# A change to a kernel

A Trainium2 kernel in raw Bass. Each change is traced through the code before it is run; then its result is given, and at the end why.

## The inputs

From the reference program:

~~~python
kernel_name = 'mk_audio_tower_d2_tok_audfeat512_r4_db443b'
~~~

The reference program's inputs, by name, type and shape:

~~~text
x: float32 [8, 4096, 128]
L0_tok_W: float32 [1, 128]
L0_tok_b: float32 [1]
L0_attn_ln_w: float32 [128]
L0_attn_Wc: float32 [128, 64]
L0_attn_Wqkv: float32 [64, 384]
L0_attn_Wreso: float32 [64, 16]
L0_attn_qn_w: float32 [32]
L0_attn_kn_w: float32 [32]
L0_attn_Wg: float32 [64, 128]
L0_attn_head_decay: float32 [4]
L0_attn_temperature: float32 [1]
L0_attn_Wp: float32 [128, 128]
L0_attn_mem_w: float32 [128]
L0_ffn_Wr: float32 [128, 8]
L0_ffn_br: float32 [8]
L0_ffn_W1: float32 [8, 128, 512]
L0_ffn_b1: float32 [8, 512]
L0_ffn_W2: float32 [8, 512, 128]
L0_ffn_b2: float32 [8, 128]
L1_attn_video_embeds: float32 [128, 64, 128]
L1_attn_Wq: float32 [128, 128]
L1_attn_bq: float32 [128]
L1_attn_Wk: float32 [128, 128]
L1_attn_bk: float32 [128]
L1_attn_Wv: float32 [128, 128]
L1_attn_bv: float32 [128]
L1_attn_Wo: float32 [128, 128]
L1_attn_bo: float32 [128]
L1_ffn_router_w: float32 [128, 8]
L1_ffn_w1: float32 [8, 128, 512]
L1_ffn_b1: float32 [8, 512]
L1_ffn_w2: float32 [8, 512, 128]
L1_ffn_b2: float32 [8, 128]
L1_ffn_gamma: float32 [8, 128]
L1_ffn_beta: float32 [8, 128]
~~~

## The kernel

This version passes the check below. Parts that the changes do not touch are left out, as marked.

~~~python
from contextlib import ExitStack
import numpy as np
import concourse.bass as bass
from concourse import mybir
F32 = mybir.dt.float32
F32R = mybir.dt.float32r
BF16 = mybir.dt.bfloat16
I32 = mybir.dt.int32
U32 = mybir.dt.uint32
ALU = mybir.AluOpType
ACT = mybir.ActivationFunctionType
X = mybir.AxisListType.X
ds = bass.ds
P = 128
B, S, D = 8, 4096, 128
BLOCK, TOP = 128, 16
L = S // BLOCK * TOP
N = B * L
G = N // P
# ... lines 20 to 23 left out
E, F = 8, 512
FC = F // P
VID, FR, H1, DH1 = 128, 64, 2, 64
KEYS = VID * FR
KC = 512
VC = KC // FR
NKC = KEYS // KC
# ... lines 31 to 37 stand in the diff
def shape_constants():
    p = np.arange(P)
    block = np.zeros((P, H0, V1))
    for h in range(H0):
        block[h * DH0:(h + 1) * DH0, h] = 1.0
    pos = np.arange(TB)[None, :] * P + p[:, None]
    inv = (1.0 / np.float32(10000.0) ** (np.arange(0, DH0, 2, dtype=np.float32) / DH0)).astype(np.float32)
    ang = pos[..., None].astype(np.float32) * inv
    e = np.arange(E)
    def row(v):
        return np.broadcast_to(np.asarray(v, np.float64).reshape(1, -1), (P, np.size(v)))
    cols = {
        "ident": np.eye(P),
        "causal": (p[None, :] >= p[:, None]) * 1.0,
        "before": (p[:, None] < p[None, :]) * 1.0,
        "headblock": block.reshape(P, -1),
        "cos": np.concatenate([np.cos(ang), np.cos(ang)], -1).reshape(P, -1),
        "sin": np.concatenate([-np.sin(ang), np.sin(ang)], -1).reshape(P, -1),
# ... lines 56 to 62 stand in the diff
        "lane": row(np.arange(P)),
        "token1": np.arange(G)[None, :] * P + p[:, None] + 1.0,
        "spare": (np.arange(SLOT_TILES[2])[None, :] % E) * P + p[:, None],
    }
    at, off = {}, 0
    for k, v in cols.items():
        at[k] = slice(off, off + v.shape[1])
# ... lines 70 to 72 left out
class Steps:
    def __init__(self, engine, semaphore):
        self.engine, self.semaphore, self.base, self.k = engine, semaphore, 0, 0
    def mark(self, instruction):
        instruction.then_inc(self.semaphore, 1)
        self.k += 1
    def wait(self):
        self.engine.wait_ge(self.semaphore, self.base + self.k)
    def wait_apart(self, mark):
        self.wait()
        self.engine.memset(mark, 0.0)
    def then(self, instruction):
        self.mark(instruction)
        self.wait()
    def turn(self, i, per):
        self.outer, self.per = self.base + self.k, per
        self.base, self.k = self.outer + i * per, 0
    def end(self, turns):
        assert self.k == self.per, (self.k, self.per)
        self.base, self.k = self.outer + turns * self.per, 0
class Kept:
    def __init__(self, nc, ctx, has):
        def sb(n, s, d=F32):
            return ctx.enter_context(nc.sbuf_tensor(n, s, d))
# ... lines 97 to 100 left out
        self.values = sb("values", [P, H1, KEYS // P, DH1])
# ... lines 102 to 108 left out
        self.result_dram = {k: nc.dram_tensor(f"result{k}", [SPARE + k * N, D], F32).ap() for k in SLOT_TILES}
    def const(self, name):
        return self.consts[:, AT[name]]
# ... lines 112 to 121 left out
def clear_semaphores(nc, first, last):
    with nc.Block() as block:
        @block.gpsimd
        def _(pool):
            pool.sem_clear(range(first.num, last.num + 1))
class LayerNorm:
    def __init__(self, nc, ctx, phase, scale=1.0, eps=LN_EPS):
        sb, _, sem = allocators(nc, ctx, phase)
        self.scale, self.eps = scale, eps
        self.stats, self.mv = sb("stats", [P, G, 6]), sb("mv", [P, G, 2])
        self.square, self.root = sb("square", [P, G]), sb("root", [P, G])
        self.steps, self.square_ready, self.root_ready = sem("norm_steps"), sem("square_ready"), sem("root_ready")
    def roots(self, pool, K):
        for b in range(B):
            part = slice(b * TB, (b + 1) * TB)
            pool.wait_ge(self.square_ready, b + 1)
            inverse_root(pool, K, self.root[:, part], self.square[:, part]).then_inc(self.root_ready, 1)
    def batches(self, dve, hidden, rows, ready, ring=B, used=None, after=None):
        for b in range(B + 1):
            if b < B:
                for g in range(b * TB, (b + 1) * TB):
                    dve.bn_stats(self.stats[:, g, :], hidden[:, g, :]).then_inc(self.steps, 1)
            if b > 0:
                dve.wait_ge(self.root_ready, b)
                if used and b > ring:
                    dve.wait_ge(used, b - ring)
                for g in range((b - 1) * TB, b * TB):
                    ins = dve.tensor_scalar(rows[:, g % (ring * TB), 0:D], hidden[:, g, :], self.mv[:, g, 0:1], self.root[:, g:g + 1],
                                            ALU.subtract, ALU.mult)
                ins.then_inc(ready, 1)
            if b < B:
                dve.wait_ge(self.steps, b * 2 * TB + TB)
                for g in range(b * TB, (b + 1) * TB):
                    dve.bn_aggr(self.mv[:, g, :], self.stats[:, g, :]).then_inc(self.steps, 1)
                dve.wait_ge(self.steps, (b + 1) * 2 * TB)
                part = slice(b * TB, (b + 1) * TB)
                dve.tensor_scalar(self.square[:, part], self.mv[:, part, 1], self.scale, self.eps, ALU.mult, ALU.add).then_inc(self.square_ready, 1)
            if after:
                after(b)
def select_and_project(nc, a, K):
    with ExitStack() as ctx:
        sb, ps, sem = allocators(nc, ctx, "select")
# ... lines 164 to 173 left out
        rows = sb("rows", [P, 2, TOP], U32)
# ... lines 175 to 197 left out
        ident = K.const("ident")
        per_token = [P, 2 * CT, D]
        with nc.Block() as block:
# ... lines 201 to 280 left out
            def _(act):
# ... lines 282 to 307 left out
                def chunk(c, s, ahead):
# ... lines 309 to 312 left out
                    for h in range(H1):
                        act.wait_ge(keys_ready, c * H1 + h + 1)
                        act.activation(K.keys[:, ds(c * KC + h * KEYS, KC)], psK[:, h, :], ACT.Identity,
                                       bias=bk2[:, h:h + 1]).then_inc(key_highs, 1)
# ... lines 317 to 346 left out
def retention(nc, a, K):
    with ExitStack() as ctx:
        sb, _, sem = allocators(nc, ctx, "retention")
        qk = sb("qk", [P, G, 2 * D])
        params = sb("params", [P, G, H0, 4])
        square = sb("square", [P, B * TB * 2 * H0])
# ... lines 353 to 366 left out
        rows_in = [sem(f"values_gates_in{i}") for i in range(2)]
# ... lines 368 to 375 left out
        ident = K.const("ident")
# ... lines 377 to 443 left out
                        steps.then(dve.tensor_tensor(cld[:, 0].rearrange("p (i h) -> p i h", i=TB), K.const("steps")[:, :, None].to_broadcast([P, TB, H0]),
                                                     rate[:, 0:1, :].to_broadcast([P, TB, H0]), ALU.mult))
# ... lines 446 to 511 left out
                    def turn_rows(b):
                        pe.wait_ge(xn_ready, b + 1)
                        if b > 1:
                            pe.wait_ge(xnT_copied, b - 1)
                        for i in range(TB):
                            mm = pe.transpose(psT[:, b % 2, i * P:(i + 1) * P], rows[:, (b % RING) * TB + i, :], ident)
                        mm.then_inc(xnT_ready, 1)
# ... lines 519 to 546 left out
        with ExitStack() as inner:
# ... lines 548 to 560 left out
            ms, root = sb2("ms", [P, 2, 2]), sb2("root", [P, 2, 2])
# ... lines 562 to 571 left out
            with nc.Block() as block:
# ... lines 573 to 580 left out
                def _(pool):
# ... lines 582 to 601 left out
                    def add_rows(p):
                        pool.wait_ge(y_read, p + 1)
                        rows = K.hidden[:, tile_of(p, 0):tile_of(p, 2), :]
# ... lines 605 to 647 left out
                def _(dve):
# ... lines 649 to 685 left out
                    def divide(p):
# ... lines 687 to 694 left out
                        dve.tensor_tensor(o[:].rearrange("p t (h d) -> p t h d", h=H0), acc[:, :, :, 0:DH0],
                                          den[:, 1, :, :, None].to_broadcast([P, 2, H0, DH0]), ALU.mult).then_inc(o_done, 1)
# ... lines 697 to 702 left out
                    def mask(p):
# ... lines 704 to 706 left out
                        dve.tensor_tensor(probs[:, p % 2], psS[:, :, 0:2 * P].rearrange("p h (t l) -> p h t l", t=2),
                                          K.const("causal")[:, None, None, :].to_broadcast([P, H0, 2, P]), ALU.mult).then_inc(probs_ready, 1)
                    def keep_states(b):
# ... lines 710 to 712 left out
                        dve.tensor_tensor(states[:], psW[:, 0:(TB - 1) * H0 * V1].rearrange("p (c n) -> p c n", c=TB - 1),
                                          K.const("headblock")[:, None, :].to_broadcast([P, TB - 1, H0 * V1]), ALU.mult).then_inc(states_ready, 1)
                    def finish(p):
                        dve.wait_ge(y_ready, p + 1)
                        dve.wait_ge(gr_ready, p + 1)
                        dve.tensor_tensor(gr[:, p % 2].rearrange("p t d -> p (t d)"), psO[:, 1], gr[:, p % 2].rearrange("p t d -> p (t d)"), ALU.mult).then_inc(y_read, 1)
# ... lines 719 to 811 left out
                            turn_o(k - 3)
        clear_semaphores(nc, s_const, norm.root_ready)
def route_and_mix(nc, a, K, top, out=None):
    last = top == 2
    if last:
# ... lines 817 to 823 stand in the diff
        sb, ps, sem = allocators(nc, ctx, phase)
        ident = K.const("ident")
        w1 = sb("w1", [P, E, F])
        w2 = sb("w2", [P, E, FC, D])
        b1 = sb("b1", [P, FC, E])
# ... lines 829 to 835 stand in the diff
        weights_landed = 16 * ((2 if last else 0) + 3 + FC)
        with ExitStack() as inner:
            sbr, psr, _ = allocators(nc, inner, phase + "route")
            norm = LayerNorm(nc, inner, phase + "norm")
            normed = sbr("normed", [P, G, width])
            router = sbr("router", [P, E])
            router_bias = sbr("router_bias", [P, E])
            normT = sbr("normT", [P, 2, L])
            logits = sbr("logits", [P, G, E])
            picked = [sbr(f"picked{k}", [P, G, E]) for k in range(top)]
            work, equal = sbr("work", [P, G, E]), sbr("equal", [P, G, E])
            peak = sbr("peak", [P, 2, G])
# ... lines 848 to 859 stand in the diff
            tile_of, lane_of = sbr("tile_of", [P, top * G]), sbr("lane_of", [P, top * G])
            lane_hot, tile_token = sbr("lane_hot", [P, HOTS, PART, P], F32R), sbr("tile_token", [P, HOTS, PART, tiles], F32R)
            token1, filled = sbr("token1", [P, tiles]), sbr("filled", [P, tiles])
            psT = psr("psT", [P, 2, L])
            psR = psr("psR", [P, 512])
            psC, psN = psr("psC", [P, 512]), psr("psN", [P, 512])
# ... lines 866 to 872 left out
            with nc.Block() as block:
                @block.sync
                def _(sp):
                    sp.dma_start(router[:], a[names["router"]]).then_inc(router_in, 16)
                    if last:
                        sp.dma_start(gamma[:].rearrange("p e d -> p (e d)"), everywhere(a["L1_ffn_gamma"].rearrange("e d -> (e d)"), E * D)).then_inc(weights_in, 16)
                        sp.dma_start(beta[:].rearrange("p e d -> p (e d)"), everywhere(a["L1_ffn_beta"].rearrange("e d -> (e d)"), E * D)).then_inc(weights_in, 16)
                    else:
                        sp.dma_start(router_bias[:], everywhere(a["L0_ffn_br"], E)).then_inc(router_in, 16)
                    sp.dma_start(w1[:], a[names["w1"]].rearrange("e d f -> d e f")).then_inc(weights_in, 16)
                    sp.dma_start(w2[:], a[names["w2"]].rearrange("e (c p) d -> p e c d", p=P)).then_inc(weights_in, 16)
                    sp.dma_start(b2[:].rearrange("p e d -> p (e d)"), everywhere(a[names["b2"]].rearrange("e d -> (e d)"), E * D)).then_inc(weights_in, 16)
# ... lines 885 to 890 left out
                    for q in range(4):
                        part = slice(q * (G // 4), (q + 1) * (G // 4))
                        sp.wait_ge(norm_ready, 2 * (q + 1))
                        sp.dma_start(table[:, part, :], normed[:, part, :]).then_inc(table_out, 16)
                    sp.wait_ge(table_out, 64)
                @block.scalar
                def _(act):
                    act.nop().then_inc(normT_copied, 2)
                    for b in range(B):
                        act.wait_ge(normT_ready, b + 1)
                        act.wait_ge(logits_ready, b + 1)
                        act.activation(normT[:, b % 2, :], psT[:, b % 2, :], ACT.Copy).then_inc(normT_copied, 1)
# ... lines 903 to 909 left out
                def _(pe):
                    pe.wait_ge(router_in, 16 if last else 32)
                    pe.nop().then_inc(logits_ready, 2)
                    def turn_rows(b):
                        pe.wait_ge(norm_ready, b + 1)
                        pe.wait_ge(normT_copied, b + 1)
                        for i in range(TB):
                            mm = pe.transpose(psT[:, b % 2, i * P:(i + 1) * P], normed[:, b * TB + i, 0:D], ident)
                        mm.then_inc(normT_ready, 1)
                    def rate(b):
                        pe.wait_ge(normT_copied, b + 3)
                        for i in range(TB):
                            g = b * TB + i
                            mm = pe.matmul(psR[:, g * E:(g + 1) * E], normT[:, b % 2, i * P:(i + 1) * P], router[:], start=True, stop=True,
                                           skip_group_check=True)
# ... lines 925 to 947 left out
                def _(dve):
# ... lines 949 to 952 left out
                    steps.mark(dve.tensor_copy(before[:], K.const("before")))
                    steps.mark(dve.memset(all_ones[:], 1.0))
                    norm.batches(dve, K.hidden, normed, norm_ready)
                    dve.wait_ge(router_in, 16 if last else 32)
# ... lines 957 to 971 left out
                    if last:
                        dve.tensor_tensor(picks[:], picked[0][:], picked[1][:], ALU.add).then_inc(picks_ready, 1)
                        dve.tensor_tensor(share[:, 0, :], peak[:, 1, :], peak[:, 0, :], ALU.subtract).then_inc(peaks_apart, 1)
                        dve.wait_ge(gates_exped, 1)
                        steps.then(dve.tensor_scalar(place[:], share[:, 1, :], 1.0, None, ALU.add))
                        steps.then(dve.reciprocal(share[:, 0, :], place[:]))
                        steps.then(dve.tensor_tensor(share[:, 1, :], share[:, 1, :], share[:, 0, :], ALU.mult))
                        dve.tensor_copy(normed[:, :, D], share[:, 0, :]).then_inc(shares_kept, 1)
                        dve.tensor_tensor(normed[:, :, D + 1], share[:, 1, :], share[:, 0, :], ALU.subtract).then_inc(shares_kept, 1)
# ... lines 981 to 994 stand in the diff
                        steps.then(dve.tensor_tensor(equal[:], picked[k][:], work[:], ALU.mult))
                        steps.then(dve.tensor_reduce(place[:], equal[:], X, ALU.add))
                        steps.then(dve.tensor_copy(slots[:, k * G:(k + 1) * G], place[:]))
                    steps.mark(dve.tensor_scalar(digits[:, 0, :], slots[:], 7, None, ALU.logical_shift_right))
                    steps.then(dve.tensor_scalar(digits[:, 1, :], slots[:], P - 1, None, ALU.bitwise_and))
                    steps.mark(dve.tensor_copy(tile_of[:], digits[:, 0, :]))
                    steps.then(dve.tensor_copy(lane_of[:], digits[:, 1, :]))
                    for i in range(parts):
                        if i >= HOTS:
                            dve.wait_ge(hots_used, i - HOTS + 1)
                        for j in range(PART):
                            c = i * PART + j
                            dve.tensor_scalar(tile_token[:, i % HOTS, j, :], K.const("lane")[:, 0:tiles], tile_of[:, c:c + 1],
# ... lines 1008 to 1015 stand in the diff
                    spare = K.const("spare")[:, 0:tiles]
                    dve.wait_ge(hots_used, parts)
                    steps.then(dve.tensor_copy(token1[:], psI[:, 0, 0:tiles]))
                    if last:
                        steps.mark(dve.tensor_scalar(second[:], psI[:, 1, 0:tiles], 1.0, None, ALU.min))
                        steps.then(dve.tensor_tensor(token1[:], psI[:, 1, 0:tiles], token1[:], ALU.add))
                    steps.mark(dve.tensor_scalar(source[:], token1[:], -1.0, 0.0, ALU.add, ALU.max))
                    steps.then(dve.tensor_scalar(filled[:], token1[:], 1.0, None, ALU.min))
                    if last:
                        steps.then(dve.scalar_tensor_tensor(token1[:], second[:], float(N), token1[:], ALU.mult, ALU.add))
                    steps.then(dve.scalar_tensor_tensor(token1[:], token1[:], float(SPARE - 1), spare, ALU.add, ALU.subtract))
                    steps.then(dve.tensor_tensor(token1[:], token1[:], filled[:], ALU.mult))
                    steps.then(dve.tensor_tensor(target[:], token1[:], spare, ALU.add))
        with ExitStack() as inner:
# ... lines 1030 to 1059 stand in the diff
                    def gather(t):
                        pool.indirect_dma_start(rows[:, t % RING, :], None, K.normed_dram[top],
                                                bass.IndirectOffsetOnAxis(ap=source[:, t:t + 1], axis=0)).then_inc(rows_in[t % RING], 16)
                    for t in range(RING):
                        gather(t)
                    for t in range(tiles):
                        pool.wait_ge(result_ready, t + 1)
                        if t + RING < tiles:
                            gather(t + RING)
# ... lines 1069 to 1202 stand in the diff
            back_in, added, stored = [sem(f"back_in{q}") for q in range(4)], sem("added"), sem("stored")
            QT = G // 4
            with nc.Block() as block:
                @block.sync
                def _(sp):
                    for q in range(4):
                        part = slice(q * QT, (q + 1) * QT)
                        for k in range(top):
                            tokens = K.result_dram[top][SPARE + k * N:SPARE + (k + 1) * N, :].rearrange("(g p) d -> p g d", p=P)
                            sp.dma_start(back[:, k, part, :], tokens[:, part, :]).then_inc(back_in[q], 16)
                    if last:
                        rows_out = out.rearrange("b (i p) d -> p (b i) d", p=P)
                        for q in range(4):
                            part = slice(q * QT, (q + 1) * QT)
                            sp.wait_ge(added, top * (q + 1))
                            sp.dma_start(rows_out[:, part, :], K.hidden[:, part, :]).then_inc(stored, 16)
                        sp.wait_ge(stored, 64)
                @block.vector
                def _(dve):
                    for q in range(4):
                        part = slice(q * QT, (q + 1) * QT)
                        dve.wait_ge(back_in[q], 16 * top)
                        for k in range(top):
                            rows = K.hidden[:, part, :]
                            dve.tensor_tensor(rows, rows, back[:, k, part, :], ALU.add).then_inc(added, 1)
                            dve.wait_ge(added, q * top + k + 1)
def cross_attention(nc, a, K):
    with ExitStack() as ctx:
        sb, ps, sem = allocators(nc, ctx, "cross")
        ident = K.const("ident")
# ... lines 1233 to 1236 left out
        with ExitStack() as inner:
            sbn, psn, _ = allocators(nc, inner, "crossnorm")
            norm = LayerNorm(nc, inner, "crossnorm")
            rows = sbn("rows", [P, G, D])
            psT = psn("psT", [P, 2, L])
            tail_set = sem("tail_set")
            with nc.Block() as block:
# ... lines 1244 to 1259 left out
                def _(act):
                    act.nop().then_inc(normT_copied, 2)
                    with act.Fori(0, B // 2) as it:
                        for s in range(2):
                            b = it * 2 + s
                            act.wait_ge(normT_ready, b + 1)
                            act.activation(qT[:, ds(b * L, L)], psT[:, s, :], ACT.Copy).then_inc(normT_copied, 1)
        with ExitStack() as inner:
# ... lines 1268 to 1285 left out
            PAIRS = (0, 1)
# ... lines 1287 to 1314 left out
            with nc.Block() as block:
                @block.tensor
                def _(pe):
                    def project(h, cols):
                        pe.matmul(psQ[:], K.wq2[:, h, :], qT[:, cols], start=True, stop=True).then_inc(q_ready, 1)
                    def logits(n, h, key, j):
# ... lines 1321 to 1323 left out
                        pe.matmul(psL[:, j, :], q_low[h][:, tile], K.keys[:, ds(key, KC)], start=False, stop=(SHIFTED_BY[j] != "TensorE"),
                                  skip_group_check=True).then_inc(logits_ready, 1)
                    def shift(n, pair):
                        units = [j for j in (2 * pair, 2 * pair + 1) if SHIFTED_BY[j] == "TensorE"]
                        if units:
                            pe.wait_ge(maxima_ready, 2 * n + (pair + 1))
# ... lines 1330 to 1340 left out
                    def mix(n, run, parity, first):
# ... lines 1342 to 1345 left out
                        for k in range(SUB):
                            part = slice((k % 2) * DH1, (k % 2 + 1) * DH1)
# ... lines 1348 to 1379 left out
                def _(dve):
# ... lines 1381 to 1389 left out
                    def subtract(n, parity, pair, reused):
# ... lines 1391 to 1422 left out
                def _(act):
# ... lines 1424 to 1426 left out
                    def exponentials(n, parity, pair):
                        for j in (2 * pair, 2 * pair + 1):
# ... lines 1429 to 1435 left out
                            else:
                                act.wait_ge(maxima_ready, 2 * n + (pair + 1))
                                for v in range(VC):
                                    video = slice(v * FR, (v + 1) * FR)
                                    ins = act.activation(into[:, video], psL[:, j, video], ACT.Exp, bias=maxima[:, j, v:v + 1].bitcast(F32))
# ... lines 1441 to 1446 left out
                    def keep_run(b, h):
                        act.wait_ge(chunks_mixed, index(b, h, NKC))
                        act.activation(head_sums[h][:, ds(b * L, L)].rearrange("p (side r) -> p side r", side=2),
                                       psA[:].rearrange("p (r side) -> p side r", side=2), ACT.Copy,
                                       scale=1.0 / VID).then_inc(run_copied, 1)
# ... lines 1452 to 1540 left out
        K = Kept(nc, ctx, a)
# ... lines 1542 to 1562 left out
~~~

## The check

Each version is built for the chip and then run in the instruction-level simulator with its race detector on. The run must end, and the outputs must be finite and agree with the reference within bounds. A version can fail by a data race, a semaphore race, a deadlock, NaN or inf, wrong values, a read of memory that it has not written, or a refusal by the build. The simulator fills memory that was never written with NaN and refuses most reads of bytes that still belong to an earlier tile.

## Change 1, to the kernel above

~~~diff
--- before.py
+++ after.py
@@ -31,7 +31,8 @@
 SUB = KC // P
 SPARE = E * P
 ROW = {1: D, 2: D + 2}
-SLOT_TILES = {1: G + E, 2: 2 * G + E}
+PAIRS = {k: (k * N + E * (2 * P - 1)) // (2 * P) for k in (1, 2)}
+SLOT_TILES = {k: 2 * PAIRS[k] for k in (1, 2)}
 LN_EPS, RMS_EPS = 1e-5, 1e-6
 LOGIT_SCALE = float(DH1) ** -0.5
 BIG = 1e30
@@ -56,7 +57,7 @@
         "steps": pos + 1.0,
         "blockrow": np.stack([p * BLOCK, (p + P) * BLOCK], 1),
         "descend": row(E - e),
-        "tiles128": row(np.arange(G) * P),
+        "pairs256": row(np.arange(G // 2) * 2 * P),
         "earlier": row((e[None, :] < e[:, None]) * 1.0),
         "minus_half": np.full((P, 1), -0.5),
         "token": np.arange(G)[None, :] * P + p[:, None],
@@ -817,7 +818,7 @@
         names = {"router": "L1_ffn_router_w", "w1": "L1_ffn_w1", "b1": "L1_ffn_b1", "w2": "L1_ffn_w2", "b2": "L1_ffn_b2"}
     else:
         names = {"router": "L0_ffn_Wr", "w1": "L0_ffn_W1", "b1": "L0_ffn_b1", "w2": "L0_ffn_W2", "b2": "L0_ffn_b2"}
-    tiles = SLOT_TILES[top]
+    tiles, pairs_of_tiles = SLOT_TILES[top], PAIRS[top]
     width = ROW[top]
     phase = f"moe{top}"
     with ExitStack() as ctx:
@@ -829,7 +830,7 @@
         b2 = sb("b2", [P, E, D])
         source, target = sb("source", [P, tiles], U32), sb("target", [P, tiles], U32)
         second = sb("second", [P, tiles])
-        owner = sb("owner", [1, tiles], I32)
+        owner = sb("owner", [1, pairs_of_tiles], I32)
         if last:
             gamma, beta = sb("gamma", [P, E, D]), sb("beta", [P, E, D])
         router_in, weights_in, bias_set = sem("router_in"), sem("weights_in"), sem("bias_set")
@@ -848,12 +849,12 @@
             share = sbr("share", [P, 2, G])
             picks = sbr("picks", [P, G, E], BF16)
             before, all_ones = sbr("before", [P, P], BF16), sbr("all_ones", [P, P], BF16)
-            many = sbr("many", [P, E, G])
+            many = sbr("many", [P, E, G // 2])
             count, first, end = sbr("count", [P, E]), sbr("first", [P, E]), sbr("end", [P, E])
             pairs = sbr("pairs", [P, E, E])
             place = sbr("place", [P, G])
-            passed = sbr("passed", [1, tiles, E])
-            tile_expert = sbr("tile_expert", [1, tiles])
+            passed = sbr("passed", [1, pairs_of_tiles, E])
+            tile_expert = sbr("tile_expert", [1, pairs_of_tiles])
             PART, HOTS = 4, 2
             parts = top * G // PART
             slots, digits = sbr("slots", [P, top * G], U32), sbr("digits", [P, 2, top * G], U32)
@@ -981,14 +982,14 @@
                     else:
                         dve.tensor_copy(picks[:], picked[0][:]).then_inc(picks_ready, 1)
                     dve.wait_ge(ranks_ready, 1)
-                    steps.then(dve.tensor_tensor(many[:], psN[:, 0:E, None].to_broadcast([P, E, G]),
-                                                 K.const("tiles128")[:, None, :].to_broadcast([P, E, G]), ALU.is_gt))
+                    steps.then(dve.tensor_tensor(many[:], psN[:, 0:E, None].to_broadcast([P, E, G // 2]),
+                                                 K.const("pairs256")[:, None, :].to_broadcast([P, E, G // 2]), ALU.is_gt))
                     steps.then(dve.tensor_reduce(count[:], many[:], X, ALU.add))
                     steps.then(dve.tensor_tensor(pairs[:], count[:, None, :].to_broadcast([P, E, E]),
                                                  K.const("earlier").rearrange("p (e f) -> p e f", e=E), ALU.mult))
                     steps.then(dve.tensor_reduce(first[:], pairs[:], X, ALU.add))
                     steps.then(dve.tensor_tensor(end[:], first[:], count[:], ALU.add))
-                    steps.then(dve.tensor_scalar(first[:], first[:], float(P), None, ALU.mult))
+                    steps.then(dve.tensor_scalar(first[:], first[:], float(2 * P), None, ALU.mult))
                     steps.then(dve.tensor_tensor(work[:], psC[:, 0:G * E].rearrange("p (g e) -> p g e", e=E),
                                                  first[:, None, :].to_broadcast([P, G, E]), ALU.add))
                     for k in range(top):
@@ -1008,8 +1009,8 @@
                                               K.const("token1")[:, c % G:c % G + 1], ALU.is_equal, ALU.mult).then_inc(tokens_ready, 1)
                         dve.tensor_tensor(lane_hot[:, i % HOTS], K.const("lane")[:, None, :].to_broadcast([P, PART, P]),
                                           lane_of[:, i * PART:(i + 1) * PART, None].to_broadcast([P, PART, P]), ALU.is_equal).then_inc(lanes_ready, 1)
-                    steps.then(dve.tensor_tensor(passed[:], K.const("lane")[0:1, 0:tiles, None].to_broadcast([1, tiles, E]),
-                                                 end[0:1, None, :].to_broadcast([1, tiles, E]), ALU.is_ge))
+                    steps.then(dve.tensor_tensor(passed[:], K.const("lane")[0:1, 0:pairs_of_tiles, None].to_broadcast([1, pairs_of_tiles, E]),
+                                                 end[0:1, None, :].to_broadcast([1, pairs_of_tiles, E]), ALU.is_ge))
                     steps.then(dve.tensor_reduce(tile_expert[:], passed[:], X, ALU.add))
                     steps.then(dve.tensor_scalar(tile_expert[:], tile_expert[:], float(E - 1), None, ALU.min))
                     steps.then(dve.tensor_copy(owner[:], tile_expert[:]))
@@ -1030,30 +1031,31 @@
             sbe, pse, _ = allocators(nc, inner, phase + "mix")
             RING = 8
             assert RING <= E
+            W = 2 * P
             rows = sbe("rows", [P, RING, width])
-            KEEP = 4 if last else 2
-            rowsT = sbe("rowsT", [P, KEEP, P])
+            KEEP = 3
+            rowsT = sbe("rowsT", [P, KEEP, W])
             w1_tile = sbe("w1_tile", [P, 2, F])
-            hidT = sbe("hidT", [P, 2, F])
+            hidT = sbe("hidT", [P, 2, FC, W])
             result = sbe("result", [P, RING, D])
-            stats, mv = sbe("stats", [P, 6]), sbe("mv", [P, 2, 2])
-            square, root, pause = sbe("square", [P, 2]), sbe("root", [P, 2]), sbe("pause", [P, 1])
-            inverse, scale = sbe("inverse", [P, 1]), sbe("scale", [P, 2])
+            stats, mv = sbe("stats", [P, 2, 6]), sbe("mv", [P, 2, 2, 2])
+            square, root = sbe("square", [P, 2, 2]), sbe("root", [P, 2, 2])
+            inverse, scale = sbe("inverse", [P, 2]), sbe("scale", [P, 2, 2])
             psX = pse("psX", [P, 2, 512])
-            psH, psY = pse("psH", [P, 2, F]), pse("psY", [P, 2, 512])
+            psH, psY = pse("psH", [P, 2, FC, W]), pse("psY", [P, 2, 512])
             rows_in = [sem(f"rows_in{i}") for i in range(RING)]
             result_out = [sem(f"result_out{i}") for i in range(RING)]
             rowsT_ready, rowsT_copied, w1_copied = sem("rowsT_ready"), sem("rowsT_copied"), sem("w1_copied")
             hid_ready, hidT_done = sem("hid_ready"), sem("hidT_done")
             mixed_ready, mixed_used, result_ready, mix_steps = sem("mixed_ready"), sem("mixed_used"), sem("result_ready"), sem("mix_steps")
-            square_ready, root_ready = sem("mix_square_ready"), sem("mix_root_ready")
-            turns = tiles // RING
-            MARKS = 6 if last else 0
-            def experts(engine, first, n):
-                _, values = nc.values_load_multi_w_load_instructions(owner[0:1, ds(first, n)], engines=(engine.engine,),
+            square_ready, root_ready, normed_ready = sem("mix_square_ready"), sem("mix_root_ready"), sem("mix_normed_ready")
+            def slot(u, i):
+                return (2 * u + i) % RING
+            def expert(engine, u):
+                _, values = nc.values_load_multi_w_load_instructions(owner[0:1, u:u + 1], engines=(engine.engine,),
                                                                      min_val=0, max_val=E - 1,
                                                                      skip_runtime_bounds_check_because="the counts are held to 0 to E - 1 where they are made")
-                return list(values)
+                return list(values)[0]
             with nc.Block() as block:
                 @block.gpsimd
                 def _(pool):
@@ -1069,134 +1071,144 @@
                         pool.indirect_dma_start(K.result_dram[top], bass.IndirectOffsetOnAxis(ap=target[:, t:t + 1], axis=0),
                                                 result[:, t % RING, :], None).then_inc(result_out[t % RING], 16)
                     for n in range(RING):
-                        pool.wait_ge(result_out[n], 16 * turns)
+                        pool.wait_ge(result_out[n], 16 * len(range(n, tiles, RING)))
                 @block.tensor
                 def _(pe):
-                    def turn_rows(s, turn):
-                        pe.wait_ge(rows_in[s], (turn + 1) * 16)
-                        pe.transpose(psX[:, s % 2, 0:P], rows[:, s, 0:D], ident).then_inc(rowsT_ready, 1)
-                    def first_product(t, s, bank_used):
-                        pe.wait_ge(w1_copied, t + 1)
-                        if bank_used:
-                            pe.wait_ge(hidT_done, t - 1)
+                    def turn_rows(u):
+                        if u > 1:
+                            pe.wait_ge(rowsT_copied, u - 1)
+                        for i in range(2):
+                            pe.wait_ge(rows_in[slot(u, i)], 16 * ((2 * u + i) // RING + 1))
+                            mm = pe.transpose(psX[:, u % 2, i * P:(i + 1) * P], rows[:, slot(u, i), 0:D], ident)
+                        mm.then_inc(rowsT_ready, 1)
+                    def first_product(u):
+                        pe.wait_ge(rowsT_copied, u + 1)
+                        pe.wait_ge(w1_copied, u + 1)
+                        if u > 1:
+                            pe.wait_ge(hidT_done, u - 1)
                         for c in range(FC):
-                            part = slice(c * P, (c + 1) * P)
-                            mm = pe.matmul(psH[:, s % 2, part], w1_tile[:, s % 2, part], rowsT[:, s % KEEP, :],
+                            mm = pe.matmul(psH[:, u % 2, c, :], w1_tile[:, u % 2, c * P:(c + 1) * P], rowsT[:, u % KEEP, :],
                                            start=True, stop=True, skip_group_check=True)
-                        mm.then_inc(hid_ready, 1)
-                    def second_product(t, s, e, bank_used):
-                        pe.wait_ge(hidT_done, t + 1)
-                        if bank_used:
-                            pe.wait_ge(mixed_used if last else result_ready, t - 1)
-                        for c in range(FC):
-                            mm = pe.matmul(psY[:, s % 2, 0:D], hidT[:, s % 2, c * P:(c + 1) * P],
-                                           w2[:].rearrange("p e c d -> p (e c d)")[:, ds(e * (FC * D) + c * D, D)],
-                                           start=(c == 0), stop=(c == FC - 1 and not last))
-                        if last:
-                            mm = pe.matmul(psY[:, s % 2, 0:D], rowsT[:, s % KEEP, :], ident, start=False, stop=True)
+                            if c % 2 == 1:
+                                mm.then_inc(hid_ready, 1)
+                    def second_product(u):
+                        e = expert(pe, u)
+                        pe.wait_ge(hidT_done, u + 1)
+                        if u > 1:
+                            pe.wait_ge(mixed_used, u - 1)
+                        for i in range(2):
+                            part = slice(i * P, (i + 1) * P)
+                            for c in range(FC):
+                                mm = pe.matmul(psY[:, u % 2, part], hidT[:, u % 2, c, part],
+                                               w2[:].rearrange("p e c d -> p (e c d)")[:, ds(e * (FC * D) + c * D, D)],
+                                               start=(c == 0), stop=(c == FC - 1 and not last), skip_group_check=True)
+                            if last:
+                                mm = pe.matmul(psY[:, u % 2, part], rowsT[:, u % KEEP, part], ident, start=False, stop=True, skip_group_check=True)
                         mm.then_inc(mixed_ready, 1)
-                    def turn(first, it, opening, closing):
-                        for s in range(RING):
-                            t = first + s
-                            pe.wait_ge(rowsT_copied, t + 1)
-                            if s < RING - 1:
-                                turn_rows(s + 1, it)
-                            elif not closing:
-                                turn_rows(0, it + 1)
-                            first_product(t, s, s >= 2 or not opening)
-                            if s >= 2 or not opening:
-                                second_product(t - 2, (s - 2) % RING, experts(pe, t - 2, 1)[0], s >= 4 or not opening)
                     pe.wait_ge(weights_in, weights_landed)
-                    turn_rows(0, 0)
-                    turn(0, 0, True, False)
-                    with pe.Fori(1, turns - 1) as it:
-                        turn(it * RING, it, False, False)
-                    turn((turns - 1) * RING, turns - 1, False, True)
-                    second_product(tiles - 2, RING - 2, experts(pe, tiles - 2, 1)[0], True)
-                    second_product(tiles - 1, RING - 1, experts(pe, tiles - 1, 1)[0], True)
+                    turn_rows(0)
+                    for u in range(pairs_of_tiles):
+                        if u + 1 < pairs_of_tiles:
+                            turn_rows(u + 1)
+                        first_product(u)
+                        if u > 0:
+                            second_product(u - 1)
+                    second_product(pairs_of_tiles - 1)
                 @block.scalar
                 def _(act):
-                    def rows_copy(t, s, e):
-                        act.wait_ge(rowsT_ready, t + 1)
-                        act.activation(rowsT[:, s % KEEP, :], psX[:, s % 2, 0:P], ACT.Copy).then_inc(rowsT_copied, 1)
-                        act.activation(w1_tile[:, s % 2, :], w1[:].rearrange("p e f -> p (e f)")[:, ds(e * F, F)], ACT.Copy).then_inc(w1_copied, 1)
-                    def activate(t, s, e, used):
-                        act.wait_ge(hid_ready, t + 1)
-                        if used:
-                            act.wait_ge(mixed_ready, t - 1)
+                    def rows_copy(u):
+                        act.wait_ge(rowsT_ready, u + 1)
+                        act.activation(rowsT[:, u % KEEP, :], psX[:, u % 2, 0:W], ACT.Copy).then_inc(rowsT_copied, 1)
+                    def weights_copy(u, e):
+                        if u > 1:
+                            act.wait_ge(hid_ready, 2 * (u - 1))
+                        act.activation(w1_tile[:, u % 2, :], w1[:].rearrange("p e f -> p (e f)")[:, ds(e * F, F)], ACT.Copy).then_inc(w1_copied, 1)
+                    def activate(u, e):
+                        if u > 1:
+                            act.wait_ge(mixed_ready, u - 1)
                         flat = b1[:].rearrange("p c e -> p (c e)")
                         for c in range(FC):
-                            ins = act.activation(hidT[:, s % 2, c * P:(c + 1) * P], psH[:, s % 2, c * P:(c + 1) * P], ACT.Relu,
-                                                 bias=flat[:, ds(e + c * E, 1)])
+                            if c % 2 == 0:
+                                act.wait_ge(hid_ready, 2 * u + c // 2 + 1)
+                            ins = act.activation(hidT[:, u % 2, c, :], psH[:, u % 2, c, :], ACT.Relu, bias=flat[:, ds(e + c * E, 1)])
                         ins.then_inc(hidT_done, 1)
-                    def deviation(t, s):
-                        if last:
-                            act.wait_ge(square_ready, t + 1)
-                            act.activation(root[:, s % 2:s % 2 + 1], square[:, s % 2:s % 2 + 1], ACT.Sqrt).then_inc(root_ready, 1)
+                    def deviation(u):
+                        act.wait_ge(square_ready, u + 1)
+                        act.activation(root[:, u % 2, :], square[:, u % 2, :], ACT.Sqrt).then_inc(root_ready, 1)
+                    def weigh(u):
+                        for i in range(2):
+                            act.wait_ge(normed_ready, 2 * u + i + 1)
+                            res = result[:, slot(u, i), :]
+                            act.activation(res, res, ACT.Copy, scale=scale[:, u % 2, i:i + 1]).then_inc(result_ready, 1)
                     act.wait_ge(weights_in, weights_landed)
-                    e = experts(act, 0, RING)
-                    rows_copy(0, 0, e[0])
-                    for s in range(1, RING):
-                        rows_copy(s, s, e[s])
-                        activate(s - 1, s - 1, e[s - 1], s >= 3)
-                        if s >= 3:
-                            deviation(s - 3, s - 3)
-                    with act.Fori(1, turns) as it:
-                        for s in range(RING):
-                            t = it * RING + s
-                            e = experts(act, t - 1, 2)
-                            rows_copy(t, s, e[1])
-                            activate(t - 1, s - 1, e[0], True)
-                            deviation(t - 3, s + 1)
-                    e = experts(act, tiles - 1, 1)
-                    activate(tiles - 1, 1, e[0], True)
-                    for s in range(3):
-                        deviation(tiles - 3 + s, s + 1)
+                    e = expert(act, 0)
+                    rows_copy(0)
+                    weights_copy(0, e)
+                    for u in range(pairs_of_tiles):
+                        if u + 1 < pairs_of_tiles:
+                            ahead = expert(act, u + 1)
+                            rows_copy(u + 1)
+                            weights_copy(u + 1, ahead)
+                        activate(u, e)
+                        e = ahead
+                        if last and u >= 2:
+                            deviation(u - 2)
+                        if last and u >= 3:
+                            weigh(u - 3)
+                    if last:
+                        for u in range(pairs_of_tiles, pairs_of_tiles + 3):
+                            if u - 2 < pairs_of_tiles:
+                                deviation(u - 2)
+                            weigh(u - 3)
                 @block.vector
                 def _(dve):
                     steps = Steps(dve, mix_steps)
                     def of_expert(table, e):
                         return table[:].rearrange("p e d -> p (e d)")[:, ds(e * D, D)]
-                    def begin(t, s, e, turn):
-                        res, mixed = result[:, s, :], psY[:, s % 2, 0:D]
-                        dve.wait_ge(mixed_ready, t + 1)
-                        if turn is not None:
-                            dve.wait_ge(result_out[s], turn * 16)
+                    def begin(u, e):
+                        res = result[:, slot(u, 0):slot(u, 0) + 2, :]
+                        mixed = psY[:, u % 2, 0:W].rearrange("p (i d) -> p i d", i=2)
+                        dve.wait_ge(mixed_ready, u + 1)
+                        if 2 * u >= RING:
+                            for i in range(2):
+                                dve.wait_ge(result_out[slot(u, i)], 16 * ((2 * u + i) // RING))
+                        ins = dve.tensor_tensor(res, mixed, of_expert(b2, e)[:, None, :].to_broadcast([P, 2, D]), ALU.add)
+                        ins.then_inc(mixed_used, 1)
                         if not last:
-                            dve.tensor_tensor(res, mixed, of_expert(b2, e), ALU.add).then_inc(result_ready, 1)
+                            dve.nop().then_inc(result_ready, 2)
                             return
-                        ins = dve.tensor_tensor(res, mixed, of_expert(b2, e), ALU.add)
-                        ins.then_inc(mixed_used, 1)
-                        dve.wait_ge(mixed_used, t + 1)
-                        steps.mark(dve.bn_stats(stats[:], res))
-                        steps.wait_apart(pause[:])
-                        steps.then(dve.bn_aggr(mv[:, s % 2, :], stats[:]))
-                        dve.tensor_scalar(square[:, s % 2:s % 2 + 1], mv[:, s % 2, 1:2], RMS_EPS, None, ALU.add).then_inc(square_ready, 1)
-                    def finish(t, s, e):
-                        if not last:
-                            return
-                        res = result[:, s, :]
-                        dve.wait_ge(root_ready, t + 1)
-                        steps.mark(dve.reciprocal(inverse[:], root[:, s % 2:s % 2 + 1]))
-                        steps.mark(dve.scalar_tensor_tensor(scale[:, s % 2:s % 2 + 1], second[:, ds(t, 1)], rows[:, s, D + 1:D + 2], rows[:, s, D:D + 1], ALU.mult, ALU.add))
-                        steps.then(dve.scalar_tensor_tensor(res, res, mv[:, s % 2, 0:1], of_expert(gamma, e), ALU.subtract, ALU.mult))
-                        steps.then(dve.scalar_tensor_tensor(res, res, inverse[:], of_expert(beta, e), ALU.mult, ALU.add))
-                        dve.tensor_scalar(res, res, scale[:, s % 2:s % 2 + 1], None, ALU.mult).then_inc(result_ready, 1)
+                        dve.wait_ge(mixed_used, u + 1)
+                        for i in range(2):
+                            steps.mark(dve.bn_stats(stats[:, i, :], res[:, i, :]))
+                        steps.wait()
+                        if u > 1:
+                            dve.wait_ge(normed_ready, 2 * (u - 1))
+                        for i in range(2):
+                            steps.mark(dve.bn_aggr(mv[:, u % 2, i, :], stats[:, i, :]))
+                        steps.wait()
+                        dve.tensor_scalar(square[:, u % 2, :], mv[:, u % 2, :, 1], RMS_EPS, None, ALU.add).then_inc(square_ready, 1)
+                    def finish(u, e):
+                        pair = slice(slot(u, 0), slot(u, 0) + 2)
+                        steps.mark(dve.tensor_tensor(scale[:, u % 2, :], second[:, 2 * u:2 * u + 2], rows[:, pair, D + 1], ALU.mult))
+                        dve.wait_ge(root_ready, u + 1)
+                        steps.then(dve.reciprocal(inverse[:], root[:, u % 2, :]))
+                        steps.mark(dve.tensor_tensor(scale[:, u % 2, :], scale[:, u % 2, :], rows[:, pair, D], ALU.add))
+                        for i in range(2):
+                            res = result[:, slot(u, i), :]
+                            steps.mark(dve.scalar_tensor_tensor(res, res, mv[:, u % 2, i, 0:1], of_expert(gamma, e), ALU.subtract, ALU.mult))
+                        steps.wait()
+                        for i in range(2):
+                            res = result[:, slot(u, i), :]
+                            dve.scalar_tensor_tensor(res, res, inverse[:, i:i + 1], of_expert(beta, e), ALU.mult, ALU.add).then_inc(normed_ready, 1)
                     dve.wait_ge(weights_in, weights_landed)
-                    e = experts(dve, 0, RING)
-                    for s in range(RING):
-                        begin(s, s, e[s], None)
-                        if s > 0:
-                            finish(s - 1, s - 1, e[s - 1])
-                    with dve.Fori(1, turns) as it:
-                        steps.turn(it - 1, RING * MARKS)
-                        for s in range(RING):
-                            t = it * RING + s
-                            e = experts(dve, t - 1, 2)
-                            begin(t, s, e[1], it)
-                            finish(t - 1, (s - 1) % RING, e[0])
-                    steps.end(turns - 1)
-                    finish(tiles - 1, RING - 1, experts(dve, tiles - 1, 1)[0])
+                    experts = []
+                    for u in range(pairs_of_tiles):
+                        experts.append(expert(dve, u))
+                        begin(u, experts[u])
+                        if last and u >= 1:
+                            finish(u - 1, experts[u - 1])
+                    if last:
+                        finish(pairs_of_tiles - 1, experts[-1])
         with ExitStack() as inner:
             sbb, _, _ = allocators(nc, inner, phase + "back")
             back = sbb("back", [P, top, G, D])
~~~

### Trace

1. The hunks in order.
 - Constants: `PAIRS` and `SLOT_TILES` change. N = 8·512 = 4096, E = 8, P = 128, so PAIRS[1] = 6136//256 = 23 and PAIRS[2] = 10232//256 = 39. Tiles become 46 and 78.
 - `tiles128` becomes `pairs256`, 16 columns.
 - `owner`, `passed` and `tile_expert` are sized by pairs; `many` has G//2 columns.
 - `first` is scaled by 256.
 - Mix buffers: `rowsT` [P,3,256], `hidT` and `psH` [P,2,4,256], stats per pair, new `normed_ready`; the pause memset goes.
 - Pool: the final waits are counted per slot.
 - PE, ACT and DVE: loops over pairs, fully unrolled; the last scaling moves to ACT (`weigh`).

2. Routing arithmetic. An expert with n tokens needs ceil(n/256) pairs. `pairs256` holds 0, 256, ..., 3840, so `is_gt` counts ceil(n/256) for n up to 4096. The largest sum over eight experts is floor((N + 8·255)/256), which is exactly `PAIRS`. `passed` compares the pair index with `end`, and `lane` has 128 columns, so 23 and 39 fit. `spare` has `SLOT_TILES[2]` = 78 columns and is sliced to `tiles`. The local `PAIRS = (0, 1)` in `cross_attention` shadows only there. Routing is consistent.

3. PSUM size. `psX` is 2 banks; `psH` is 2·4·256·4 = 8 KiB, 4 banks; `psY` is 2 banks. The total is 8 of 8. Each matmul output is 256 or 128 fp32 columns within one bank. SBUF growth in the mix stage is about 1 KiB for `rowsT` and 4 KiB for `hidT`; a total cannot be formed from the printed lines.

4. Do PE and ACT meet in a `psH` bank? Chunks c = 0,1 fill one bank, and `hid_ready` rises at c = 1; chunks 2,3 fill the next. ACT waits `2 * u + c // 2 + 1` at c = 0 and c = 2, so it reads only a finished bank. Reuse waits `hidT_done, u - 1`, which covers activate(u-2). In `psY` the second half's start clears only written-bits of the first half, whose data is already complete; reuse waits `mixed_used, u - 1`. Both close.

5. Does `rowsT` with `KEEP = 3` survive? rows_copy(u+1) overwrites pair u-2's entry after `rowsT_ready` reaches u+2. On PE, turn_rows(u+1) follows second_product(u-2), and the Trainium skill's tensor engine page says matmuls start and complete in program order. The entry is free.

6. The top = 1 ending of `begin`: `dve.nop().then_inc(result_ready, 2)` follows the `tensor_tensor` into `res`, with no wait on `mixed_used` between. The Trainium skill's PSUM page states that a nop is a sequencer instruction whose increment can fire while the preceding engine instruction is in flight. Pool waits `result_ready, t + 1` and scatters `result[:, t % RING, :]`. Nothing then orders the write before the DMA read if this nop behaves as described. This is a possible data race in top = 1, depending on how the nop is modelled.

7. Top = 1 flow for progress: turn_rows(4) needs gather(8), which needs `result_ready` ≥ 1, given by begin(0), which needs second_product(0). PE issues second_product(0) in trip u = 1, before turn_rows(4) in trip 3. ACT takes no part in `result_ready`. Top = 1 advances.

8. Top = 2 flow, same question, but `result_ready` now comes only from ACT's `weigh`. Pool gathers tiles 0 to 7 first, which are pairs 0 to 3. Then it runs `pool.wait_ge(result_ready, t + 1)` followed by `gather(t + RING)`, so tile 8 is gathered after result_ready ≥ 1.
 PE trip 0: turn_rows(1), first_product(0). Trip 1: turn_rows(2), first_product(1), second_product(0). Trip 2: turn_rows(3), first_product(2), second_product(1). Trip 3 opens with turn_rows(4): slot(4,0) = 8 % 8 = 0, so it waits `rows_in[0]` ≥ 16·(8//8 + 1) = 32. Only gather(8) brings the second 16.
 ACT trip 0: rows_copy(1), activate(0). Trip 1: rows_copy(2), activate(1). Trip 2: rows_copy(3), activate(2), deviation(0). Trip 3: rows_copy(4) comes first and waits `rowsT_ready` ≥ 5; only after it come weights_copy(4), activate(3), deviation(1) and `weigh(u - 3)` = weigh(0).

9. Does any other path raise `result_ready` before ACT's trip 3? In `begin` with `last`, the nop branch is not taken; `finish` raises `normed_ready`, not `result_ready`. No priming of `result_ready` or `rows_in` is printed. The chain is therefore: rows_copy(4) waits turn_rows(4), which waits gather(8), which waits weigh(0), which stands behind rows_copy(4) on ACT's own stream. This is a closed cycle on every schedule. DVE would reach finish(0), but second_product(2) sits behind turn_rows(4), so begin(2) also stalls.

10. The remaining places in top = 2. `scale[:, u % 2]` is written in `finish` before the wait on `root_ready`, while weigh(u-2) may still read it; the ring's gather dependency would supply the order, but through the same cycle. `mv` reuse waits `normed_ready, 2 * (u - 1)`, which covers finish(u-2). The `expert` calls now make 62 loads per engine, and DVE holds 39 values; the Trainium skill does not say what register limit the builder keeps.

11. Weighing. The cycle of step 9 is certain once the second routing stage (top = 2) runs, with `rowsT_ready` stuck at 4 and `result_ready` at 0. The nop of step 6 comes earlier in time but is only possible, depending on how its completion is treated. Register pressure is a lesser doubt. The forecast is that the run hangs in the top = 2 mix stage, with a data race on `result` in top = 1 as the runner-up.

Verdict before the run: it deadlocks (chance of passing: 4 in 100).

### Result

The version failed with a data race.

~~~text
RaceCondition: Single-core race (core 0)
READ(moe1mix_result) without proper synchronization with prior op WRITE(moe1mix_result) which is DVE instruction #614, but this READ is only synchronized with DVE instructions through #613. The current op is SDMA packets on SWDGE queue 0 (qPoolDynamic) engines 0,1,2,3,4,5,6,7,8,9,10,11,12,13,14,15 (#41 on engine 0).
Prior Instruction I-5960 : DVE TensorTensor out=[dt.float32@moe1mix_result_set:[[1024, 128], [1, 256]]] in=[dt.float32@moe1mix_psY_set:[[1024, 128], [1, 256]], dt.float32@moe1_b2_set:R[DVE_tmp_5965][[1024, 128], [0, 2], [1, 128]]] op=AluOpType.add  update:S[moe1_mixed_used]++1
Current Instruction I-3564 :  PL DMACopy out=[dt.float32@result1_set:[[128, 5120], [1, 128]]] in=[dt.float32@moe1mix_result_set:[[1024, 128], [1, 128]], dt.uint32@moe1_target_set:[[46, 128], [1, 1]], R[Pool_last_index_3562]] queue=qPoolDynamic mode=Copy oob_is_err=True cce_op=AluOpType.bypass single_packet=False ant_dge_precooked=False  update:S[moe1_result_out0]+=16
~~~

## Trying a fix

Step 6 found it: DVE #614 is top = 1's `tensor_tensor` into `result`, and the nop's `result_ready` covers only #613. The wait on `mixed_used` must precede that nop. Step 9's cycle, hidden behind it, needs `weigh` one trip earlier on ACT; both are mended.

~~~diff
--- before.py
+++ after.py
@@ -1154,11 +1154,9 @@
                         if last and u >= 2:
                             deviation(u - 2)
-                        if last and u >= 3:
-                            weigh(u - 3)
+                            weigh(u - 2)
                     if last:
-                        for u in range(pairs_of_tiles, pairs_of_tiles + 3):
-                            if u - 2 < pairs_of_tiles:
-                                deviation(u - 2)
-                            weigh(u - 3)
+                        for u in range(pairs_of_tiles, pairs_of_tiles + 2):
+                            deviation(u - 2)
+                            weigh(u - 2)
                 @block.vector
                 def _(dve):
@@ -1175,8 +1173,8 @@
                         ins = dve.tensor_tensor(res, mixed, of_expert(b2, e)[:, None, :].to_broadcast([P, 2, D]), ALU.add)
                         ins.then_inc(mixed_used, 1)
+                        dve.wait_ge(mixed_used, u + 1)
                         if not last:
                             dve.nop().then_inc(result_ready, 2)
                             return
-                        dve.wait_ge(mixed_used, u + 1)
                         for i in range(2):
                             steps.mark(dve.bn_stats(stats[:, i, :], res[:, i, :]))
~~~

The nop now follows the completed add. In top = 2, weigh(0) comes in ACT trip 2 and needs only second_product(1), which PE reaches before turn_rows(4), so gathers 8 and 9 can run. The tail makes two turns and still weighs all 39 pairs. Each deviation(u - 1) follows weigh(u - 2), which orders the reuse of `scale`. The main risk is a later fault in top = 2, which has not run yet. Chance of passing: 80 in 100.

The patched version passed the check.

The run confirms that the patched version passes; it was not run on a chip. Both faults are cured, though no run tested either hunk alone. The forecast's "needs only second_product(1)" is false: `deviation(0)` also stands behind `activate(2)`, hence `first_product(2)`, which PE issues earlier. DVE now holds the top = 1 nop until the add completes, and ACT meets each `weigh` a trip sooner.

## Why change 1 failed

The Trainium skill's PSUM page gives the rule: a nop is a sequencer instruction, so its increment follows the dispatch of earlier engine work and not its completion. Before the change `.then_inc(result_ready, 1)` sat on the top = 1 `tensor_tensor` itself, which protected the scatter. By that rule a chip would be harmed too: the scatter could send stale or half-written rows.

The trace in hindsight. Step 6 found the exact pair but called it "a possible data race in top = 1, depending on how the nop is modelled", and step 11 called it "only possible" and ranked a later hang above it. The rule it had cited settles the order: an increment on a nop, with no wait or drain between it and the producer, does not signal completion, and Pool waits on nothing else that covers the write.

The cycle of steps 8 and 9 stands on recount, but its hang was not run, because the race in the earlier stage stopped the check first. In the patched version `weigh(0)` comes before `rows_copy(4)` on ACT.

Step 10 overstated the cover for `scale`. In the failing version the last `turn_rows(38)` needs tiles 76 and 77, gathered at `result_ready` 69 and 70, which proves only weigh(34). Were the cycle alone removed, finish(37) could overwrite the entry that weigh(35) reads (not run). In the patched version weigh(35) stands before activate(38), which second_product(38) and so begin(38) and finish(37) wait for.

Two figures in the trace hold for one stage only. The pair bound in step 2 needs `k * N` in place of N, which is 2N for top = 2. In step 3 `rowsT` grows by 1 KiB for top = 2 but by 2 KiB for top = 1, where `KEEP` was 2.

To carry over. When a change moves a completion increment from a compute instruction to a trailing nop, check whether every waiter on that data still rests on the producer's completion, for example through an increment attached to the producer or to a later compute instruction of its engine, waited on directly or by the same engine before the nop, or through a drain behind the producer and before the increment. If one does not, rank it as a race, ahead of faults in a later stage.
